# A change to a kernel

A Trainium2 kernel in raw Bass. Each change is traced through the code before it is run; then its result is given, and at the end why.

## The inputs

From the reference program:

~~~python
kernel_name = 'mk_hybrid_d1_jaxref_r8_f778f1'
~~~

The reference program's inputs, by name, type and shape:

~~~text
L0_attn_a_x: float32 [1, 1024, 256]
L0_attn_a_Win: float32 [12320, 256]
L0_attn_a_Wout: float32 [256, 2048]
L0_attn_a_A_log: float32 [32]
L0_attn_a_dt_bias: float32 [32]
L0_attn_a_conv_w_x: float32 [32, 64, 4]
L0_attn_a_conv_w_b: float32 [32, 128, 4]
L0_attn_a_conv_w_c: float32 [32, 128, 4]
L0_attn_b_in_proj_w: float32 [256, 1344]
L0_attn_b_conv_w: float32 [768, 4]
L0_attn_b_conv_b: float32 [768]
L0_attn_b_A_log: float32 [64]
L0_attn_b_D: float32 [64]
L0_attn_b_dt_bias: float32 [64]
L0_attn_b_norm_w: float32 [512]
L0_attn_b_out_proj_w: float32 [512, 256]
L0_ffn_wa: float32 [256, 16]
L0_ffn_rg: float32 [16, 256, 128]
L0_ffn_rgb: float32 [16, 128]
L0_ffn_rw1: float32 [16, 256, 128]
L0_ffn_rb1: float32 [16, 128]
L0_ffn_rw2: float32 [16, 128, 256]
L0_ffn_rb2: float32 [16, 256]
L0_ffn_sg: float32 [2, 256, 128]
L0_ffn_sgb: float32 [2, 128]
L0_ffn_sw1: float32 [2, 256, 128]
L0_ffn_sb1: float32 [2, 128]
L0_ffn_sw2: float32 [2, 128, 256]
L0_ffn_sb2: float32 [2, 256]
~~~

## The kernel

This version passes the check below. Parts that the changes do not touch are left out, as marked.

~~~python
from contextlib import ExitStack
import numpy as np
import concourse.bass as bass
from concourse import mybir
from concourse.alu_op_type import AluOpType as ALU
ACT = mybir.ActivationFunctionType
F32 = mybir.dt.float32
F32R = mybir.dt.float32r
AX_X = mybir.AxisListType.X
P = 128
T, D = 1024, 256
NC = T // P
KD = D // P
TAPS = 4
NS = 128
BANK = 512
HA, PA = 32, 64
PAIRS = HA * PA // P
GROUP = 2
HB, PB = 64, 8
WB = HB * PB
XT = WB // P
QUAD = 32
SUBS = QUAD // PB
E, F, SH = 16, 128, 2
EXPERTS = E + SH
SPLITS = 6
ARENA = 36600
DECAY_FLOOR = -105.0
QUANTUM = 1.5 * 2.0 ** 13
MASKED = -30000.0
class Mark:
    def __init__(self, sem, value):
        self.sem, self.value = sem, value
class Lane:
    def __init__(self, engine, sem):
        self.engine, self.sem, self.count, self.reached = engine, sem, 0, {}
    def wait(self, *marks):
        for m in flat(marks):
            if m.value > self.reached.get(m.sem.name, 0):
                self.engine.wait_ge(m.sem, m.value)
                self.reached[m.sem.name] = m.value
    def do(self, build, *after, mark=True):
        self.wait(*after)
        instruction = build(self.engine)
        if mark:
            instruction.then_inc(self.sem, 1)
            self.count += 1
        return self.last()
    def last(self):
        return Mark(self.sem, self.count)
    def then(self, build, *after):
        return self.do(build, self.last(), *after)
    def copy(self, stream, dst, src, *after):
        self.wait(*after)
        self.engine.dma_start(dst, src).then_inc(stream.sem, 16)
        stream.count += 16
        return Mark(stream.sem, stream.count)
def flat(marks):
    out = []
    for m in marks:
        out += flat(m) if isinstance(m, (list, tuple)) else [m]
    return [m for m in out if m is not None]
class Stream:
    def __init__(self, sem):
        self.sem, self.count = sem, 0
class Ring:
    def __init__(self, buffers):
        self.buffers, self.users, self.n = buffers, [[] for _ in buffers], 0
    def take(self):
        i = self.n % len(self.buffers)
        self.n += 1
        before, self.users[i] = self.users[i], []
        return self.buffers[i], before, self.users[i]
def spread(ap, n):
    return ap.unsqueeze(len(ap.shape)).to_broadcast([*ap.shape, n])
def hybrid_block(nc, io):
    with ExitStack() as ctx:
        def sb(name, shape, dtype=F32):
            return ctx.enter_context(nc.sbuf_tensor(name, shape, dtype))
        def sem(name):
            return ctx.enter_context(nc.semaphore(name))
        PE, AC, DV, PO, SP = (Lane(engine, sem(f"{name}_done")) for name, engine in (
            ("pe", nc.tensor), ("act", nc.scalar), ("dve", nc.vector), ("pool", nc.gpsimd), ("sp", nc.sync)))
        x = sb("x", [P, NC, D])
        v = sb("v", [P, NC, D])
        vT = sb("vT", [P, 2, KD, T], F32R)
        ident = sb("ident", [P, P])
        tri = sb("tri", [P, P])
        ones = sb("ones", [P, P])
        revidx = sb("revidx", [P, E])
        neghalf = sb("neghalf", [P, 2 * NC])
        bn6 = sb("bn6", [P, NC, 6])
        bn2 = sb("bn2", [P, NC, 2])
        rstd = sb("rstd", [P, NC])
        eps_rstd = sb("eps_rstd", [P, NC])
        bcast = [sb(f"bcast{i}", [P, T])[:, :] for i in range(4)]
        split = sb("split", [P, SPLITS, 2, KD, P], F32R)
        narrow = sb("narrow", [P, 2, KD, HB], F32R)
        arena = sb("arena", [P, ARENA])
        psum = ctx.enter_context(nc.psum_tensor("psum", [P, 8 * BANK], F32))
        wide = Ring([psum[:, 2 * i * BANK:(2 * i + 2) * BANK] for i in range(2)])
        work = Ring([psum[:, i * BANK:(i + 1) * BANK] for i in range(4, 8)])
        scratch_a = nc.dram_tensor("scratch_a", [HA, T], F32).ap()
        scratch_b = nc.dram_tensor("scratch_b", [HB, T], F32).ap()
        scratch_e = [nc.dram_tensor(f"scratch_e{i}", [E, T], F32).ap() for i in range(2)]
        streams = {}
        def stream(name):
            if name not in streams:
                streams[name] = Stream(sem(f"dma_{name}"))
            return streams[name]
        bcast_ring = Ring(list(range(len(bcast))))
        def load_rows(row, *after):
            i, before, users = bcast_ring.take()
            m = SP.copy(stream(f"bcast{i}"), bcast[i], row.to_broadcast([P, T]), before, *after)
            return bcast[i], m, users
        def join():
            marks = [L.last() for L in (PE, AC, DV, PO)] + [Mark(s.sem, s.count) for s in streams.values()]
            for L in (PE, AC, DV, PO, SP):
                L.wait(marks)
# ... lines 121 to 126 left out
        def layer_norm(m_in, before):
# ... lines 128 to 152 left out
            return [m_v], done
        def softplus(raw, n, dst, tmp, m):
            pos, e_, u, l = (tmp[i][:, 0:n] for i in range(4))
            DV.then(lambda e: e.tensor_scalar(pos, raw, 0.0, None, ALU.max), m)
            m = DV.then(lambda e: e.scalar_tensor_tensor(out=e_, in0=pos, scalar=-2.0, in1=raw, op0=ALU.mult, op1=ALU.add))
            m = AC.do(lambda e: e.activation(e_, e_, ACT.Exp), m)
            m = DV.do(lambda e: e.tensor_scalar(u, e_, 1.0, None, ALU.add), m)
            m_l = AC.do(lambda e: e.activation(l, u, ACT.Ln), m)
            DV.then(lambda e: e.scalar_tensor_tensor(out=e_, in0=u, scalar=-1.0, in1=e_, op0=ALU.add, op1=ALU.subtract))
            DV.then(lambda e: e.tensor_tensor(pos, pos, l, ALU.add), m_l)
            DV.then(lambda e: e.reciprocal(u, u), m_l)
            DV.then(lambda e: e.tensor_tensor(u, u, e_, ALU.mult))
            return DV.then(lambda e: e.tensor_tensor(dst, pos, u, ALU.subtract))
        def split_narrow(w, m_w, width):
            hi, lo = narrow[:, 0, :, 0:width], narrow[:, 1, :, 0:width]
            m = DV.do(lambda e: e.tensor_copy(hi, w), m_w, PE.last())
            return DV.do(lambda e: e.tensor_tensor(lo, w, hi.bitcast(F32), ALU.subtract), m)
        PRODUCTS = ((0, 0), (1, 0), (0, 1))
        def project_narrow(width, m_w, m_vT):
            bank, free, users = work.take()
            for c in range(NC):
                for n, (k, (i, j)) in enumerate((k, p) for k in range(KD) for p in PRODUCTS):
                    m = PE.do(lambda e: e.matmul(bank[:, c * width:(c + 1) * width], vT[:, j, k, c * P:(c + 1) * P],
                                                 narrow[:, i, k, 0:width], start=(n == 0), stop=(n == 3 * KD - 1)),
                              m_vT[c // 2], m_w, free, mark=(c == NC - 1))
            return bank, m, users
        def decays(H, raw, m_raw, a_log, m_alog, scratch, small):
            n = H * NC
            f = {}
            for i, name in enumerate(("dt", "t0", "t1", "t2", "t3", "hi", "lo", "cumhi", "cumlo", "tothi",
                                      "totlo", "wd", "dec")):
                f[name] = small[:, i, :]
            m = softplus(raw, n, f["dt"], [small[:, i, :] for i in range(1, 5)], m_raw)
            a = f["t0"]
            m_ea = AC.do(lambda e: e.activation(a_log, a_log, ACT.Exp), m_alog)
            DV.then(lambda e: e.scalar_tensor_tensor(out=a.rearrange("p (h c) -> p h c", c=NC),
                                                     in0=f["dt"].rearrange("p (h c) -> p h c", c=NC), scalar=-1.0,
                                                     in1=spread(a_log, NC), op0=ALU.mult, op1=ALU.mult), m_ea)
            DV.then(lambda e: e.tensor_scalar(a, a, DECAY_FLOOR, None, ALU.max))
            DV.then(lambda e: e.tensor_scalar(f["hi"], a, QUANTUM, None, ALU.add))
            DV.then(lambda e: e.tensor_scalar(f["hi"], f["hi"], QUANTUM, None, ALU.subtract))
            m = DV.then(lambda e: e.tensor_tensor(f["lo"], a, f["hi"], ALU.subtract))
            for lhs, m_lhs, src, dst in ((tri, m_tri, "hi", "cumhi"), (tri, m_tri, "lo", "cumlo"),
                                         (ones, m_ones, "hi", "tothi"), (ones, m_ones, "lo", "totlo")):
                bank, free, users = work.take()
                mp = PE.do(lambda e, lhs=lhs, src=src, bank=bank: e.matmul(bank[:, 0:n], lhs[:, :], f[src],
                                                                           start=True, stop=True), m, m_lhs, free)
                m_c = DV.do(lambda e, dst=dst, bank=bank: e.tensor_copy(f[dst], bank[:, 0:n]), mp)
                users.append(m_c)
                if dst == "cumhi":
                    bank, free, users = work.take()
                    for q in range(n // P):
                        mp = PE.do(lambda e, q=q, bank=bank: e.transpose(
                            bank[:, q * P:(q + 1) * P], f["cumhi"][:, q * P:(q + 1) * P], ident[:, :]), m_c, m_ident, free)
                    rows = f["t1"]
                    m_r = DV.do(lambda e, bank=bank: e.tensor_copy(rows, bank[:, 0:n]), mp)
                    users.append(m_r)
                    m_scr = SP.copy(stream("scratch"), scratch.rearrange("(q g) (c t) -> (g c) q t", q=n // P, c=NC),
                                    rows.rearrange("p (q t) -> p q t", t=P), m_r)
            AC.do(lambda e: e.activation(f["t2"], f["cumlo"], ACT.Exp), DV.last())
            m = AC.do(lambda e: e.activation(f["t3"], f["cumlo"], ACT.Exp, scale=-1.0))
            f["elo"], f["ehi"] = f["t2"], f["t0"]
            m_dtl = DV.then(lambda e: e.tensor_tensor(f["t3"], f["t3"], f["dt"], ALU.mult), m)
            f["dtl"] = f["t3"]
            AC.do(lambda e: e.activation(f["ehi"], f["cumhi"], ACT.Exp))
            DV.then(lambda e: e.tensor_tensor(f["wd"], f["tothi"], f["cumhi"], ALU.subtract))
            DV.then(lambda e: e.tensor_tensor(f["wd"], f["wd"], f["totlo"], ALU.add))
            m = DV.then(lambda e: e.tensor_tensor(f["dec"], f["tothi"], f["totlo"], ALU.add))
            AC.do(lambda e: e.activation(f["wd"], f["wd"], ACT.Exp), m)
            m = AC.do(lambda e: e.activation(f["dec"], f["dec"], ACT.Exp))
            return f, [m, m_dtl], m_scr
        def conv(tile_out, bank, m_pe, w, m_w, free, users, marks, bias=None):
            m = AC.do(lambda e: e.activation(tile_out, bank, ACT.Identity, scale=w[:, TAPS - 1:TAPS],
                                             bias=0.0 if bias is None else bias), m_pe, m_w, free)
            late_silu()
            for s in range(1, TAPS):
                yield
                m = DV.do(lambda e, s=s: e.scalar_tensor_tensor(
                    out=tile_out[:, s:T], in0=bank[:, 0:T - s], scalar=w[:, TAPS - 1 - s:TAPS - s],
                    in1=tile_out[:, s:T], op0=ALU.mult, op1=ALU.add), m, m_w)
            users.append(m)
            yield
            silus.append((tile_out, m, marks))
        silus = []
        def late_silu():
            for tile_out, m, marks in silus:
                marks.append(AC.do(lambda e: e.activation(tile_out, tile_out, ACT.Silu), m))
            silus.clear()
        split_ring = Ring([split[:, i] for i in range(SPLITS)])
        def split_tile(raw, m_raw):
            w, free, users = split_ring.take()
            m = AC.do(lambda e: e.copy(w[:, 0], raw), m_raw, free)
            m = PO.do(lambda e: e.tensor_tensor(w[:, 1], raw, w[:, 0].bitcast(F32), ALU.subtract), m, free)
            return w, m, users
        def product(bank, w, half, m_w, m_vT, free):
            for n, (k, (i, j)) in enumerate((k, p) for k in range(KD) for p in PRODUCTS):
                m = PE.do(lambda e: e.matmul(bank, w[:, i, k, :], vT[:, j, k, half * BANK:(half + 1) * BANK],
                                             start=(n == 0), stop=(n == 3 * KD - 1)),
                          m_w, m_vT, free, mark=(n == 3 * KD - 1))
            return m
        def project(w, m_w, w_users, m_vT):
            bank, free, users = wide.take()
            for half in range(2):
                m = product(bank[:, half * BANK:(half + 1) * BANK], w, half, m_w, m_vT, free)
            w_users.append(m)
            return bank, m, users
        class Arena:
            def __init__(self):
                self.at = 0
            def __call__(self, n):
                self.at += n
                assert self.at <= ARENA, self.at
                return arena[:, self.at - n:self.at]
        A = Arena()
        TILES = 6
        CONV = TILES - 1
        w_ring = Ring([A(KD * TILES * P).rearrange("p (k i m) -> p k i m", k=KD, i=TILES) for _ in range(2)])
        cv_ring = Ring([A(CONV * T).rearrange("p (i t) -> p i t", i=CONV) for _ in range(2)])
        z_ring = Ring([A(T) for _ in range(3)])
        cw = A(PAIRS * 5 * TAPS).rearrange("p (j i k) -> p j i k", i=5, k=TAPS)
        wdt = A(KD * HA).rearrange("p (k h) -> p k h", k=KD)
        dtb, alog = A(HA), A(HA)
        raw_a = A(HA * NC)
        small_a = A(13 * HA * NC).rearrange("p (i n) -> p i n", i=13)
        u_ring = Ring([(A(T).rearrange("p (c m) -> p c m", c=NC), A(T).rearrange("p (c m) -> p c m", c=NC))])
        bt_ring = Ring([A(T) for _ in range(2)])
        st_ring = Ring([A(NC * PA).rearrange("p (c m) -> p c m", c=NC) for _ in range(2)])
        y_ring = Ring([A(T).rearrange("p (c m) -> p c m", c=NC) for _ in range(2)])
        y2 = A(T)
        elo2 = A(HA * NC)
        gated = Ring([A(GROUP * T).rearrange("p (g t) -> p g t", g=GROUP) for _ in range(2)])
        wout_ring = Ring([A(GROUP * D).rearrange("p (g d) -> p g d", g=GROUP) for _ in range(2)])
        nrm = [A(2 * NC) for _ in range(2)]
        m_cw = SP.copy(stream("cw"), cw, io["conv_a"])
        m_wdt = SP.copy(stream("wdt"), wdt, io["wdt_a"])
        m_dtb = SP.copy(stream("dtb"), dtb, io["dtb_a"].to_broadcast([P, HA]))
        m_alog = SP.copy(stream("alog"), alog, io["alog_a"].to_broadcast([P, HA]))
        wq = {}
        def load_pair(j):
            w, before, users = w_ring.take()
            wq[j] = (w, SP.copy(stream(f"wa{j % 2}"), w, io["w_a"][j], before), users)
        load_pair(0)
        load_pair(1)
        m_zero = [PO.do(lambda e, b=b: e.memset(b[:, 0, :], 0.0)) for b in st_ring.buffers]
        _, m_vT = layer_norm(m_x, None)
        def project_dt(wdt, m_wdt, H, bias, m_bias, raw):
            m = split_narrow(wdt, m_wdt, H)
            bank, m, users = project_narrow(H, m, m_vT)
            m = DV.do(lambda e: e.tensor_tensor(raw.rearrange("p (h c) -> p h c", c=NC),
                                                bank[:, 0:H * NC].rearrange("p (c h) -> p h c", c=NC),
                                                spread(bias, NC), ALU.add), m, m_bias)
            users.append(m)
            return m
        m = project_dt(wdt, m_wdt, HA, dtb, m_dtb, raw_a)
        fa, m_fa, m_scr = decays(HA, raw_a, m, alog, m_alog, scratch_a, small_a)
        m = DV.then(lambda e: e.tensor_tensor(elo2, fa["elo"], fa["elo"], ALU.mult), m_fa)
        m_fa = [m_fa, DV.then(lambda e: e.tensor_scalar(elo2, elo2, 1.0 / PA, None, ALU.mult))]
        def fac(name, h):
            return fa[name][:, h * NC:(h + 1) * NC]
        conv_out, z_out, rows, heads_y, group = {}, {}, {}, {}, {}
        split_a = {}
        def split_weights(j, i):
            for n in range(len(split_a), min(j * TILES + i + SPLITS - 1, PAIRS * TILES)):
                jj, ii = n // TILES, n % TILES
                w, m_w, users = wq[jj]
                split_a[n] = split_tile(w[:, :, ii, :], m_w)
                if ii == TILES - 1:
                    users.append(split_a[n][1])
                    if jj + 2 < PAIRS:
                        load_pair(jj + 2)
            return split_a[j * TILES + i]
# ... lines 324 to 339 left out
        PROJECT_STEPS = 5 * CONV + 2
        def load_decays(j):
            for h in (2 * j, 2 * j + 1):
                rows[h] = load_rows(scratch_a[h:h + 1, :], m_scr)
        def exponents_head(h):
            buf, m, users = rows[h]
            r3 = buf.rearrange("p (c t) -> p c t", t=P)
            m = PO.do(lambda e: e.tensor_tensor(r3, r3, spread(fac("cumhi", h), P), ALU.subtract), m, m_fa)
            m = PO.do(lambda e: e.affine_select(out=r3, in_=r3, compare_op=ALU.is_ge, fill=MASKED, base=0,
                                                pattern=[[0, NC], [1, P]], channel_multiplier=-1), m)
            rows[h] = (buf, m, users)
        def decay_pair(j):
            for h in (2 * j, 2 * j + 1):
                buf, m, users = rows[h]
                rows[h] = (buf, AC.do(lambda e: e.activation(buf, buf, ACT.Exp), m), users)
        def unit(columns, n, after, evacuate):
            bank, free, users = work.take()
            for i in range(n):
                m = PE.do(columns(bank, i), after, free, mark=(i == n - 1))
            m = evacuate(bank, m)
            users.append(m)
            return m
        def transposes(src):
            return lambda bank, i: lambda e: e.transpose(bank[:, i * P:(i + 1) * P], src(i), ident[:, :])
        def chunk(ap, c):
            return ap[:, c * P:(c + 1) * P]
# ... lines 366 to 371 left out
                def evacuate(bank, m):
                    src = bank.rearrange("p (c m) -> p c m", c=4)
                    for g in range(2):
                        sl = slice(g * PA, (g + 1) * PA)
                        m = DV.do(lambda e: e.tensor_tensor(U[:, cs, sl], src[:, :, sl],
                                                            spread(fac("dtl", 2 * j + g)[:, cs], PA), ALU.mult),
                                  m, m_fa, u_free)
                    return m
# ... lines 380 to 387 left out
            def turn_b(g, q):
                s = head[g]
                if q == 0:
                    s["bt"], s["bt_free"], s["bt_users"] = bt_ring.take()
                    s["m_bt"] = []
                s["m_bt"].append(unit(
                    transposes(lambda i: chunk(out[:, 1 + g, :], 4 * q + i)), 4, [m_cv[1 + g], m_ident],
                    lambda bank, m: AC.do(lambda e: e.copy(s["bt"][:, q * BANK:(q + 1) * BANK], bank), m, s["bt_free"])))
            def mix(g, q):
                s = head[g]
                buf, m_e, _ = rows[2 * j + g]
                half = buf[:, q * BANK:(q + 1) * BANK]
                s.setdefault("m_m", []).append(unit(
                    lambda bank, i: lambda e: e.matmul(chunk(bank, i), chunk(out[:, 1 + g, :], 4 * q + i),
                                                       chunk(out[:, 3 + g, :], 4 * q + i), start=True, stop=True),
                    4, [m_cv[1 + g], m_cv[3 + g]],
                    lambda bank, m: DV.do(lambda e: e.tensor_tensor(half, bank, half, ALU.mult), m, m_e)))
# ... lines 405 to 530 left out
                def products(bank, i):
                    c, g = 2 * q + i // GROUP, i % GROUP
                    return lambda e: e.matmul(bank[:, (c % 2) * D:(c % 2 + 1) * D], gt[:, g, c * P:(c + 1) * P],
                                              wo[:, g, :], start=(g == 0), stop=(g == GROUP - 1))
# ... lines 535 to 542 left out
        SCAN_STEPS = 25
        def interleave(first, n_first, second, n_second):
            done = [0, 0]
            live = [first, second]
            while any(live):
                rate = [done[0] / n_first if live[0] else 9e9, done[1] / n_second if live[1] else 9e9]
                i = 0 if rate[0] <= rate[1] else 1
                if next(live[i], live) is live:
                    live[i] = None
                done[i] += 1
        def pair_steps(j):
            if j + 1 < PAIRS:
                load_decays(j + 1)
            for n, _ in enumerate(scan_pair(j)):
                if n in (9, 13) and j + 1 < PAIRS:
                    exponents_head(2 * (j + 1) + (n == 13))
                if n == 18 and j + 1 < PAIRS:
                    decay_pair(j + 1)
                yield
# ... lines 562 to 565 left out
        for _ in project_pair(0):
# ... lines 567 to 570 left out
        for _ in finish_pair(PAIRS - 1):
            pass
        for _ in project_out(len(full)):
            pass
        m_xa = [m_xa[c // 2] for c in range(NC)]
        join()
        def experts(n, m_in):
            G = Arena()
            wg_ring = Ring([tuple(G(KD * F).rearrange("p (k f) -> p k f", k=KD) for _ in range(2)) + (G(D),)
                            for _ in range(4)])
            wa = G(KD * E).rearrange("p (k e) -> p k e", k=KD)
            gb, ub = G(EXPERTS), G(EXPERTS)
            aff, key, one, comb, c2 = (G(NC * E).rearrange("p (e c) -> p e c", c=NC) for _ in range(5))
            m1, m2, km, den = (G(NC) for _ in range(4))
            combT = G(T)
            b2w = G(D)
            gate_ring = Ring([G(BANK) for _ in range(3)])
            hid_ring = Ring([G(BANK) for _ in range(3)])
            wq = {}
            order = list(range(E, EXPERTS)) + list(range(E))
            def load_expert(p):
                i = order[p]
                w, before, users = wg_ring.take()
                got = []
                for part, name in zip(w, ("wg", "wu", "wd")):
                    m = SP.copy(stream(f"{name}{p % 4}"), part, io[name][i], before)
                    got.append(m)
                wq[i] = (w, got, users)
            m_wa = SP.copy(stream("wa_e"), wa, io["wa_e"])
            m_gb = SP.copy(stream("gb"), gb, io["gb"])
            m_ub = SP.copy(stream("ub"), ub, io["ub"])
            m_b2 = SP.copy(stream("b2"), b2w[0:EXPERTS, :], io["b2"])
            for i in range(4):
                load_expert(i)
            m_v, m_vT = layer_norm(m_in, None)
            bank, m, users = project_narrow(E, split_narrow(wa, m_wa, E), m_vT)
            m = AC.do(lambda e: e.activation(aff, bank[:, 0:NC * E].rearrange("p (c e) -> p e c", c=NC), ACT.Exp,
# ... lines 608 to 611 left out
            def by_chunk(ap):
                return ap.rearrange("p e c -> p c e")
            def over_e(ap):
                return ap.unsqueeze(1).to_broadcast([P, E, NC])
            def first_best(src, best, onehot):
                DV.then(lambda e: e.tensor_reduce(best, by_chunk(src), AX_X, ALU.max))
                DV.then(lambda e: e.tensor_tensor(key, src, over_e(best), ALU.is_equal))
                DV.then(lambda e: e.tensor_tensor(by_chunk(key), by_chunk(key),
                                                  revidx[:, :].unsqueeze(1).to_broadcast([P, NC, E]), ALU.mult), m_rev)
                DV.then(lambda e: e.tensor_reduce(km, by_chunk(key), AX_X, ALU.max))
                DV.then(lambda e: e.tensor_tensor(onehot, key, over_e(km), ALU.is_equal))
# ... lines 623 to 626 left out
            DV.then(lambda e: e.tensor_tensor(c2, one, over_e(m2), ALU.mult))
            DV.then(lambda e: e.tensor_tensor(comb, comb, c2, ALU.add))
            DV.then(lambda e: e.tensor_tensor(den, m1, m2, ALU.add))
            DV.then(lambda e: e.reciprocal(den, den))
            m = DV.then(lambda e: e.tensor_tensor(comb, comb, over_e(den), ALU.mult))
# ... lines 632 to 634 left out
            users.append(m)
            m_scr = SP.copy(stream("scratch"), scratch_e[n].rearrange("e (c t) -> (e c) t", c=NC),
                            c2.rearrange("p e c -> p (e c)"), m)
            m = DV.do(lambda e: e.memset(combT[0:EXPERTS, :], 1.0))
            m_cT = SP.copy(stream("combT"), combT[0:E, :], scratch_e[n], m, m_scr)
            m_res = PO.do(lambda e: e.tensor_tensor(x[:, :, :], x[:, :, :], v[:, :, :], ALU.add), m_v)
            banks = [psum[:, i * BANK:(i + 1) * BANK] for i in range(8)]
            out_free = flat([work.users[i] for i in range(4)])
            up = Ring([(psum[:, 0:BANK], psum[:, BANK:2 * BANK]), (psum[:, 2 * BANK:3 * BANK], psum[:, 3 * BANK:4 * BANK])])
            up.users = [list(wide.users[0]), list(wide.users[1])]
            hidden, rowsof = {}, {}
            split_e = []
            def split_up(i):
                p = order.index(i)
                while len(split_e) < min(p + 3, EXPERTS):
                    (wg, wu, _), m_w, users = wq[order[len(split_e)]]
                    split_e.append((split_tile(wg, m_w), split_tile(wu, m_w)))
                    users.append(split_e[-1][1][1])
                return split_e[p]
            def up_half(i, half):
                (bg, bu), free, users = up.take()
                for bank, (w, m_w, w_users) in zip((bg, bu), split_up(i)):
                    m = product(bank, w, half, m_w, m_vT, free)
                    if half == 1:
                        w_users.append(m)
                gate, g_free, g_users = gate_ring.take()
                hid, h_free, h_users = hid_ring.take()
                m_g = AC.do(lambda e: e.activation(gate, bg, ACT.Gelu, bias=gb[:, i:i + 1]), m, m_gb, g_free)
                if i < E:
                    rb, m_rb, rb_users = rowsof[i]
                    m_g = PO.do(lambda e: e.tensor_tensor(gate, gate, rb[:, half * BANK:(half + 1) * BANK], ALU.mult),
                                m_g, m_rb)
                    rb_users.append(m_g)
                m = DV.do(lambda e: e.scalar_tensor_tensor(out=hid, in0=bu, scalar=ub[:, i:i + 1], in1=gate,
                                                           op0=ALU.add, op1=ALU.mult), m, m_g, m_ub, h_free)
                users += [m, m_g]
                g_users.append(m)
                hidden[i, half] = (hid, m, h_users)
            def out_cols(c):
                return psum[:, 4 * BANK + c * D:4 * BANK + (c + 1) * D]
            def down_half(i, half):
                (wg, wu, wd), m_w, w_users = wq[i]
                hid, m_h, h_users = hidden.pop((i, half))
                for c in range(4 * half, 4 * half + 4):
                    m = PE.do(lambda e, c=c: e.matmul(out_cols(c), hid[:, (c % 4) * P:(c % 4 + 1) * P], wd,
                                                      start=False, stop=(i == order[-1]), skip_group_check=True),
                              m_h, mark=(c % 4 == 3))
                h_users.append(m)
                if half == 1:
                    w_users.append(m)
                return m
            steps = [(i, half) for i in order for half in range(2)]
            for s, (i, half) in enumerate(steps):
                if half == 0:
                    p = order.index(i)
                    for nxt in order[p:p + 3]:
                        if nxt < E and nxt not in rowsof:
                            rowsof[nxt] = load_rows(scratch_e[n][nxt:nxt + 1, :], m_scr)
                up_half(i, half)
                if s == 2:
                    for c in range(NC):
                        PE.do(lambda e, c=c: e.matmul(out_cols(c), combT[0:EXPERTS, c * P:(c + 1) * P],
                                                      b2w[0:EXPERTS, :], start=(c % 2 == 0), stop=False,
                                                      skip_group_check=True), m_cT, m_b2, out_free)
                if s >= 2:
                    down_half(*steps[s - 2])
                if s >= 3 and s % 2 == 1 and s // 2 + 3 < len(order):
                    load_expert(s // 2 + 3)
            m_last = [down_half(*s) for s in steps[-2:]]
            m_out = []
            for q in range(4):
                m = DV.do(lambda e, q=q: e.tensor_tensor(
                    x[:, 2 * q:2 * q + 2, :], banks[4 + q].rearrange("p (c d) -> p c d", c=2),
                    x[:, 2 * q:2 * q + 2, :], ALU.add), m_last[q // 2], m_res)
                m_out += [m, m]
            join()
            return m_out
        m_x1 = experts(0, m_xa)
        B = Arena()
        w_ring = Ring([B(KD * P).rearrange("p (k m) -> p k m", k=KD) for _ in range(3)])
        cw = B(6 * TAPS).rearrange("p (i k) -> p i k", k=TAPS)
        cb, nw = B(6), B(XT)
        wdt = B(KD * HB).rearrange("p (k h) -> p k h", k=KD)
        dtb, alog, dskip = B(HB), B(HB), B(HB)
        xt = B(XT * T).rearrange("p (i t) -> p i t", i=XT)
        zc = B(XT * T).rearrange("p (i t) -> p i t", i=XT)
        u_padded = B(NC * 4 * SUBS * QUAD).rearrange("p (c j s w) -> p c j s w", c=NC, j=4, s=SUBS)
        early = u_padded.rearrange("p c j s w -> p (c j s w)")
        Bt, Ct, Bs = (early[:, i * T:(i + 1) * T] for i in range(3))
        ud_ring = Ring([early[:, 3 * T + i * WB:3 * T + (i + 1) * WB] for i in range(2)])
        G, intra = B(T), B(T)
        U = B(NC * WB).rearrange("p (c m) -> p c m", c=NC)
        Dx = B(NC * WB).rearrange("p (c m) -> p c m", c=NC)
        y = B(NC * WB).rearrange("p (c m) -> p c m", c=NC)
        st_ring = Ring([B(WB) for _ in range(2)])
        wout = B(XT * D).rearrange("p (i d) -> p i d", i=XT)
        ssq, rms = B(NC), B(NC)
        small_b = B(13 * HB * NC).rearrange("p (i n) -> p i n", i=13)
        raw_b = y.rearrange("p c m -> p (c m)")[:, 0:HB * NC]
        m_cw = SP.copy(stream("cw"), cw, io["conv_b"])
        m_cb = SP.copy(stream("cb"), cb, io["convbias_b"])
        m_nw = SP.copy(stream("nw"), nw, io["norm_b"])
        m_wdt = SP.copy(stream("wdt"), wdt, io["wdt_b"])
        m_dtb = SP.copy(stream("dtb"), dtb, io["dtb_b"].to_broadcast([P, HB]))
        m_alog = SP.copy(stream("alog"), alog, io["alog_b"].to_broadcast([P, HB]))
        m_dsk = SP.copy(stream("dskip"), dskip, io["d_b"].to_broadcast([P, HB]))
        m_wout = SP.copy(stream("wo"), wout, io["wout_b"])
        m_cw = DV.do(lambda e: e.tensor_scalar(cw, cw, 0.5, None, ALU.mult), m_cw)
        _, m_vT = layer_norm(m_x1, None)
        def project_b(i):
            while len(split_b) < min(i + 3, 6 + XT):
                n = len(split_b)
                w, before, users = w_ring.take()
                m_w = SP.copy(stream(f"wb{n % 3}"), w, io["w_b"][n], before)
                split_b.append(split_tile(w, m_w))
                users.append(split_b[-1][1])
            return project(*split_b[i], m_vT)
        split_b = []
        m = project_dt(wdt, m_wdt, HB, dtb, m_dtb, raw_b)
        fb, m_fb, m_scr = decays(HB, raw_b, m, alog, m_alog, scratch_b, small_b)
        m_cv = []
        for i, dst in enumerate([Bt, Ct] + [xt[:, q, :] for q in range(XT)]):
            bank, m, users = project_b(i)
            for _ in conv(dst, bank, m, cw[:, i, :], [m_cw, m_cb], None, users, m_cv, bias=cb[:, i:i + 1]):
                pass
        late_silu()
        m_z = []
        for q in range(XT):
            bank, m, users = project_b(6 + q)
            m = AC.do(lambda e, q=q, bank=bank: e.activation(zc[:, q, :], bank, ACT.Silu, scale=0.25), m)
            users.append(m)
            m_z.append(m)
        m_bs, m_g, m_u = [], [], []
        for q in range(2):
            bank, free, users = work.take()
            for c in range(4 * q, 4 * q + 4):
                m = PE.do(lambda e, c=c, bank=bank: e.transpose(bank[:, (c % 4) * P:(c % 4 + 1) * P],
                                                                Bt[:, c * P:(c + 1) * P], ident[:, :]), m_cv[0], free)
            m = AC.do(lambda e, q=q, bank=bank: e.copy(Bs[:, q * BANK:(q + 1) * BANK], bank), m)
            users.append(m)
            m_bs.append(m)
            bank, free, users = work.take()
            for c in range(4 * q, 4 * q + 4):
                m = PE.do(lambda e, c=c, bank=bank: e.matmul(bank[:, (c % 4) * P:(c % 4 + 1) * P],
                                                             Bt[:, c * P:(c + 1) * P], Ct[:, c * P:(c + 1) * P],
                                                             start=True, stop=True), m_cv[0:2], free)
            m = AC.do(lambda e, q=q, bank=bank: e.copy(G[:, q * BANK:(q + 1) * BANK], bank), m)
            users.append(m)
            m_g.append(m)
        g3 = G.rearrange("p (c t) -> p c t", t=P)
        m_g = PO.do(lambda e: e.affine_select(out=g3, in_=g3, compare_op=ALU.is_ge, fill=0.0, base=0,
                                              pattern=[[0, NC], [1, P]], channel_multiplier=-1), m_g)
        def per_head(name, c):
            return spread(fb[name].rearrange("p (h c) -> p h c", c=NC)[:, :, c], PB)
        def heads(ap):
            return ap.rearrange("p (h m) -> p h m", m=PB)
        for c in range(NC):
            bank, free, users = work.take()
            for i in range(XT):
                m = PE.do(lambda e, i=i, c=c, bank=bank: e.transpose(bank[:, i * P:(i + 1) * P],
                                                                     xt[:, i, c * P:(c + 1) * P], ident[:, :]),
                          m_cv[2 + i], free)
            m_t = m
            m = DV.do(lambda e, c=c, bank=bank: e.tensor_tensor(heads(U[:, c, :]), heads(bank), per_head("dtl", c),
                                                                ALU.mult), m_t, m_fb)
            m_u.append(m)
            m = DV.do(lambda e, c=c, bank=bank: e.tensor_tensor(heads(Dx[:, c, :]), heads(bank),
                                                                spread(dskip, PB), ALU.mult), m_t, m_dsk)
            users.append(m)
        m_y = []
        m_y.append(PO.do(lambda e: e.memset(y[:, 0, :], 0.0), m_fb))
        st_prev, m_st = None, None
        for c in range(NC - 1):
            (ud, ud_free, ud_users), (st, st_free, st_users) = ud_ring.take(), st_ring.take()
            m = PO.do(lambda e, c=c, ud=ud: e.tensor_tensor(heads(ud), heads(U[:, c, :]), per_head("wd", c), ALU.mult),
                      m_u[c], m_fb, ud_free)
            bank, free, users = work.take()
            m = PE.do(lambda e, c=c, ud=ud, bank=bank: e.matmul(bank, Bs[:, c * P:(c + 1) * P], ud,
                                                                start=True, stop=True), m, m_bs, free)
            ud_users.append(m)
            if c == 0:
                m_st = DV.do(lambda e, st=st, bank=bank: e.tensor_copy(st, bank), m, st_free)
            else:
                md = DV.do(lambda e, c=c, st=st, old=st_prev: e.tensor_tensor(heads(st), heads(old), per_head("dec", c),
                                                                             ALU.mult), m_st, st_free, m_fb)
                m_st = DV.do(lambda e, st=st, bank=bank: e.tensor_tensor(st, bank, st, ALU.add), m, md)
                st_prev_users.append(m_st)
            users.append(m_st)
            st_prev, st_prev_users = st, st_users
            bank, free, users = work.take()
            m = PE.do(lambda e, c=c, st=st, bank=bank: e.matmul(bank, Ct[:, (c + 1) * P:(c + 2) * P], st,
                                                                start=True, stop=True), m_st, m_cv[1], free)
            st_users.append(m)
            m = DV.do(lambda e, c=c, bank=bank: e.tensor_tensor(heads(y[:, c + 1, :]), heads(bank),
                                                                per_head("ehi", c + 1), ALU.mult), m, m_fb)
            users.append(m)
            m_y.append(m)
        spare = [xt[:, i, :] for i in range(XT)]
        spare += [v[:, i * 4:(i + 1) * 4, :].rearrange("p c d -> p (c d)") for i in range(2)]
        for buf in spare:
            bcast.append(buf)
            bcast_ring.buffers.append(len(bcast) - 1)
            bcast_ring.users.append([m_u, PE.last()])
        rows = {}
        AHEAD = len(bcast) - 4
        ON_POOL, OF = 8, 16
        by_turn = [16 * i + SUBS * j + s for i in range(XT) for s in range(SUBS) for j in range(4)]
        def load_head(h):
            rows[h] = load_rows(scratch_b[h:h + 1, :], m_scr)
        def exponents(h):
            buf, m, users = rows[h]
            cum = fb["cumhi"][:, h * NC:(h + 1) * NC]
            r3 = buf.rearrange("p (c t) -> p c t", t=P)
            if h * ON_POOL % OF < ON_POOL:
                m = PO.do(lambda e: e.tensor_tensor(r3, r3, spread(cum, P), ALU.subtract), m, m_fb)
                m = PO.do(lambda e: e.affine_select(out=r3, in_=r3, compare_op=ALU.is_ge, fill=MASKED, base=0,
                                                    pattern=[[0, NC], [1, P]], channel_multiplier=-1), m)
            else:
                for c in range(NC):
                    m = DV.do(lambda e: e.tensor_scalar(r3[:, c, :], r3[:, c, :], cum[:, c:c + 1], 0.0,
                                                        ALU.subtract, ALU.min), m, m_fb, mark=(c == NC - 1))
            rows[h] = (buf, m, users)
        def decay_head(h):
            buf, m, users = rows[h]
            rows[h] = (buf, AC.do(lambda e: e.activation(buf, buf, ACT.Exp), m), users)
        m_pad = PO.do(lambda e: e.memset(early, 0.0), m_y, PE.last(), DV.last())
        for n in range(AHEAD):
            load_head(by_turn[n])
        for n in range(3):
            exponents(by_turn[n])
        for n in range(2):
            decay_head(by_turn[n])
        m_yb = []
        pad_users, intra_users = [], []
        def pad(i):
            cs = slice(i * P, (i + 1) * P)
            src = U[:, :, cs].rearrange("p c (j s m) -> p c j s m", j=4, m=PB)
            for s in range(SUBS):
                m = AC.do(lambda e: e.copy(u_padded[:, :, :, s, s * PB:(s + 1) * PB], src[:, :, :, s, :]),
                          m_pad, m_u, pad_users)
            return m
        def finish_tile(i, pair, m, users):
            m = AC.do(lambda e: e.copy(intra, pair), m, intra_users)
            users.append(m)
            ws = slice(i * P, (i + 1) * P)
            for q in range(2):
                cs = slice(4 * q, 4 * q + 4)
                m_t = unit(transposes(lambda c: chunk(intra, 4 * q + c)), 4, [m, m_ident],
                           lambda bank, m: DV.do(lambda e: e.tensor_tensor(
                               y[:, cs, ws], bank.rearrange("p (c m) -> p c m", c=4), y[:, cs, ws], ALU.add), m, m_y))
            intra_users[:] = [PE.last()]
            for q in range(NC // 4):
                cs = slice(4 * q, 4 * q + 4)
                for c in range(4 * q, 4 * q + 4):
                    elo = fb["elo"].rearrange("p (h c) -> p h c", c=NC)[:, 16 * i:16 * (i + 1), c]
                    m = PO.do(lambda e: e.tensor_tensor(heads(y[:, c, ws]), heads(y[:, c, ws]), spread(elo, PB), ALU.mult), m_t)
                m = PO.do(lambda e: e.tensor_tensor(y[:, cs, ws], y[:, cs, ws], Dx[:, cs, ws], ALU.add), m)
            m_yb.append(m)
        late = None
        for n, h in enumerate(by_turn):
            i, s, j = n // 16, n // 4 % SUBS, n % 4
            if n % 16 == 0:
                m_up = pad(i)
                pair, free, p_users = wide.take()
                batch = []
            if n + AHEAD < HB:
                load_head(by_turn[n + AHEAD])
            if n + 3 < HB:
                exponents(by_turn[n + 3])
            if n + 2 < HB:
                decay_head(by_turn[n + 2])
            buf, m, users = rows.pop(h)
            m = DV.do(lambda e: e.tensor_tensor(buf, buf, G, ALU.mult), m, m_g)
            batch.append((buf, m, users))
# ... lines 909 to 967 left out
def kernel(**inputs):
# ... lines 969 to 971 left out
    def k_major(w):
        return w.reshape(KD, P, -1).transpose(1, 0, 2)
# ... lines 974 to 982 left out
    order = [wib[:, 2 * WB:2 * WB + NS], wib[:, 2 * WB + NS:2 * WB + 2 * NS]]
# ... lines 984 to 988 left out
    def up(routed, shared):
        return np.concatenate([routed, shared]).reshape(EXPERTS, KD, P, F).transpose(0, 2, 1, 3)
# ... lines 991 to 1020 left out
    io = {n: nc.dram_tensor(f"in_{n}", t.shape, F32, kind="ExternalInput").ap() for n, t in arrays.items()}
    io["out"] = nc.dram_tensor("out", (T, D), F32, kind="ExternalOutput").ap()
# ... lines 1023 to 1026 left out
~~~

## The check

Each version is built for the chip and then run in the instruction-level simulator with its race detector on. The run must end, and the outputs must be finite and agree with the reference within bounds. A version can fail by a data race, a semaphore race, a deadlock, NaN or inf, wrong values, a read of memory that it has not written, or a refusal by the build. The simulator fills memory that was never written with NaN and refuses most reads of bytes that still belong to an earlier tile.

## Change 1, to the kernel above

~~~diff
--- before.py
+++ after.py
@@ -24,8 +24,8 @@
 SUBS = QUAD // PB
 E, F, SH = 16, 128, 2
 EXPERTS = E + SH
-SPLITS = 6
-ARENA = 36600
+SPLITS = 5
+ARENA = 33200
 DECAY_FLOOR = -105.0
 QUANTUM = 1.5 * 2.0 ** 13
 MASKED = -30000.0
@@ -96,6 +96,8 @@
         eps_rstd = sb("eps_rstd", [P, NC])
         bcast = [sb(f"bcast{i}", [P, T])[:, :] for i in range(4)]
         split = sb("split", [P, SPLITS, 2, KD, P], F32R)
+        split_down = sb("split_down", [P, 3, 2, D], F32R)
+        split_hid = sb("split_hid", [P, 2, 2, BANK], F32R)
         narrow = sb("narrow", [P, 2, KD, HB], F32R)
         arena = sb("arena", [P, ARENA])
         psum = ctx.enter_context(nc.psum_tensor("psum", [P, 8 * BANK], F32))
@@ -176,7 +178,7 @@
                                                  narrow[:, i, k, 0:width], start=(n == 0), stop=(n == 3 * KD - 1)),
                               m_vT[c // 2], m_w, free, mark=(c == NC - 1))
             return bank, m, users
-        def decays(H, raw, m_raw, a_log, m_alog, scratch, small):
+        def decays(H, raw, m_raw, a_log, m_alog, scratch, small, skip=None, m_skip=None):
             n = H * NC
             f = {}
             for i, name in enumerate(("dt", "t0", "t1", "t2", "t3", "hi", "lo", "cumhi", "cumlo", "tothi",
@@ -212,6 +214,11 @@
             AC.do(lambda e: e.activation(f["t2"], f["cumlo"], ACT.Exp), DV.last())
             m = AC.do(lambda e: e.activation(f["t3"], f["cumlo"], ACT.Exp, scale=-1.0))
             f["elo"], f["ehi"] = f["t2"], f["t0"]
+            if skip is not None:
+                f["skip"] = f["lo"]
+                DV.then(lambda e: e.tensor_tensor(f["skip"].rearrange("p (h c) -> p h c", c=NC),
+                                                  f["t3"].rearrange("p (h c) -> p h c", c=NC), spread(skip, NC),
+                                                  ALU.mult), m, m_skip)
             m_dtl = DV.then(lambda e: e.tensor_tensor(f["t3"], f["t3"], f["dt"], ALU.mult), m)
             f["dtl"] = f["t3"]
             AC.do(lambda e: e.activation(f["ehi"], f["cumhi"], ACT.Exp))
@@ -278,7 +285,7 @@
         bt_ring = Ring([A(T) for _ in range(2)])
         st_ring = Ring([A(NC * PA).rearrange("p (c m) -> p c m", c=NC) for _ in range(2)])
         y_ring = Ring([A(T).rearrange("p (c m) -> p c m", c=NC) for _ in range(2)])
-        y2 = A(T)
+        y2 = v[:, 0:NC // 2, :].rearrange("p c d -> p (c d)")
         elo2 = A(HA * NC)
         gated = Ring([A(GROUP * T).rearrange("p (g t) -> p g t", g=GROUP) for _ in range(2)])
         wout_ring = Ring([A(GROUP * D).rearrange("p (g d) -> p g d", g=GROUP) for _ in range(2)])
@@ -585,7 +592,9 @@
             combT = G(T)
             b2w = G(D)
             gate_ring = Ring([G(BANK) for _ in range(3)])
-            hid_ring = Ring([G(BANK) for _ in range(3)])
+            hid_ring = Ring([G(BANK) for _ in range(2)])
+            hid2_ring = Ring([split_hid[:, i] for i in range(2)])
+            down_ring = Ring([split_down[:, i] for i in range(3)])
             wq = {}
             order = list(range(E, EXPERTS)) + list(range(E))
             def load_expert(p):
@@ -643,13 +652,17 @@
             up = Ring([(psum[:, 0:BANK], psum[:, BANK:2 * BANK]), (psum[:, 2 * BANK:3 * BANK], psum[:, 3 * BANK:4 * BANK])])
             up.users = [list(wide.users[0]), list(wide.users[1])]
             hidden, rowsof = {}, {}
-            split_e = []
+            split_e, split_d = [], {}
             def split_up(i):
                 p = order.index(i)
-                while len(split_e) < min(p + 3, EXPERTS):
-                    (wg, wu, _), m_w, users = wq[order[len(split_e)]]
+                while len(split_e) < min(p + 2, EXPERTS):
+                    (wg, wu, wd), m_w, users = wq[order[len(split_e)]]
                     split_e.append((split_tile(wg, m_w), split_tile(wu, m_w)))
-                    users.append(split_e[-1][1][1])
+                    w2, free, users2 = down_ring.take()
+                    m = AC.do(lambda e: e.copy(w2[:, 0], wd), m_w, free)
+                    m = PO.do(lambda e: e.tensor_tensor(w2[:, 1], wd, w2[:, 0].bitcast(F32), ALU.subtract), m, free)
+                    users.append(m)
+                    split_d[order[len(split_e) - 1]] = (w2, m, users2)
                 return split_e[p]
             def up_half(i, half):
                 (bg, bu), free, users = up.take()
@@ -669,16 +682,21 @@
                                                            op0=ALU.add, op1=ALU.mult), m, m_g, m_ub, h_free)
                 users += [m, m_g]
                 g_users.append(m)
-                hidden[i, half] = (hid, m, h_users)
+                hid2, free2, h2_users = hid2_ring.take()
+                m = DV.do(lambda e: e.tensor_copy(hid2[:, 0], hid), m, free2)
+                m = DV.do(lambda e: e.tensor_tensor(hid2[:, 1], hid, hid2[:, 0].bitcast(F32), ALU.subtract), m, free2)
+                h_users.append(m)
+                hidden[i, half] = (hid2, m, h2_users)
             def out_cols(c):
                 return psum[:, 4 * BANK + c * D:4 * BANK + (c + 1) * D]
             def down_half(i, half):
-                (wg, wu, wd), m_w, w_users = wq[i]
-                hid, m_h, h_users = hidden.pop((i, half))
+                w2, m_w, w_users = split_d[i]
+                hid2, m_h, h_users = hidden.pop((i, half))
                 for c in range(4 * half, 4 * half + 4):
-                    m = PE.do(lambda e, c=c: e.matmul(out_cols(c), hid[:, (c % 4) * P:(c % 4 + 1) * P], wd,
-                                                      start=False, stop=(i == order[-1]), skip_group_check=True),
-                              m_h, mark=(c % 4 == 3))
+                    for n, (iw, ih) in enumerate(PRODUCTS):
+                        m = PE.do(lambda e: e.matmul(out_cols(c), hid2[:, ih, (c % 4) * P:(c % 4 + 1) * P], w2[:, iw],
+                                                     start=False, stop=(i == order[-1] and n == 2), skip_group_check=True),
+                                  m_h, m_w, mark=(c % 4 == 3 and n == 2))
                 h_users.append(m)
                 if half == 1:
                     w_users.append(m)
@@ -724,7 +742,6 @@
         ud_ring = Ring([early[:, 3 * T + i * WB:3 * T + (i + 1) * WB] for i in range(2)])
         G, intra = B(T), B(T)
         U = B(NC * WB).rearrange("p (c m) -> p c m", c=NC)
-        Dx = B(NC * WB).rearrange("p (c m) -> p c m", c=NC)
         y = B(NC * WB).rearrange("p (c m) -> p c m", c=NC)
         st_ring = Ring([B(WB) for _ in range(2)])
         wout = B(XT * D).rearrange("p (i d) -> p i d", i=XT)
@@ -751,7 +768,7 @@
             return project(*split_b[i], m_vT)
         split_b = []
         m = project_dt(wdt, m_wdt, HB, dtb, m_dtb, raw_b)
-        fb, m_fb, m_scr = decays(HB, raw_b, m, alog, m_alog, scratch_b, small_b)
+        fb, m_fb, m_scr = decays(HB, raw_b, m, alog, m_alog, scratch_b, small_b, dskip, m_dsk)
         m_cv = []
         for i, dst in enumerate([Bt, Ct] + [xt[:, q, :] for q in range(XT)]):
             bank, m, users = project_b(i)
@@ -788,6 +805,7 @@
             return spread(fb[name].rearrange("p (h c) -> p h c", c=NC)[:, :, c], PB)
         def heads(ap):
             return ap.rearrange("p (h m) -> p h m", m=PB)
+        m_y0 = []
         for c in range(NC):
             bank, free, users = work.take()
             for i in range(XT):
@@ -798,11 +816,13 @@
             m = DV.do(lambda e, c=c, bank=bank: e.tensor_tensor(heads(U[:, c, :]), heads(bank), per_head("dtl", c),
                                                                 ALU.mult), m_t, m_fb)
             m_u.append(m)
-            m = DV.do(lambda e, c=c, bank=bank: e.tensor_tensor(heads(Dx[:, c, :]), heads(bank),
-                                                                spread(dskip, PB), ALU.mult), m_t, m_dsk)
+            m = DV.do(lambda e, c=c, bank=bank: e.tensor_tensor(heads(y[:, c, :]), heads(bank), per_head("skip", c),
+                                                                ALU.mult), m_t, m_fb)
             users.append(m)
+            m_y0.append(m)
         m_y = []
-        m_y.append(PO.do(lambda e: e.memset(y[:, 0, :], 0.0), m_fb))
+        m_y.append(m_y0[0])
+        part_ring = Ring([intra[:, i * WB:(i + 1) * WB] for i in range(2)])
         st_prev, m_st = None, None
         for c in range(NC - 1):
             (ud, ud_free, ud_users), (st, st_free, st_users) = ud_ring.take(), st_ring.take()
@@ -825,9 +845,12 @@
             m = PE.do(lambda e, c=c, st=st, bank=bank: e.matmul(bank, Ct[:, (c + 1) * P:(c + 2) * P], st,
                                                                 start=True, stop=True), m_st, m_cv[1], free)
             st_users.append(m)
-            m = DV.do(lambda e, c=c, bank=bank: e.tensor_tensor(heads(y[:, c + 1, :]), heads(bank),
-                                                                per_head("ehi", c + 1), ALU.mult), m, m_fb)
+            part, p_free, p_users = part_ring.take()
+            m = DV.do(lambda e: e.tensor_tensor(heads(part), heads(bank), per_head("ehi", c + 1), ALU.mult),
+                      m, m_fb, p_free)
             users.append(m)
+            m = PO.do(lambda e: e.tensor_tensor(y[:, c + 1, :], y[:, c + 1, :], part, ALU.add), m, m_y0[c + 1])
+            p_users.append(m)
             m_y.append(m)
         spare = [xt[:, i, :] for i in range(XT)]
         spare += [v[:, i * 4:(i + 1) * 4, :].rearrange("p c d -> p (c d)") for i in range(2)]
@@ -865,7 +888,7 @@
         for n in range(2):
             decay_head(by_turn[n])
         m_yb = []
-        pad_users, intra_users = [], []
+        pad_users, intra_users = [], [m_y]
         def pad(i):
             cs = slice(i * P, (i + 1) * P)
             src = U[:, :, cs].rearrange("p c (j s m) -> p c j s m", j=4, m=PB)
@@ -888,7 +911,6 @@
                 for c in range(4 * q, 4 * q + 4):
                     elo = fb["elo"].rearrange("p (h c) -> p h c", c=NC)[:, 16 * i:16 * (i + 1), c]
                     m = PO.do(lambda e: e.tensor_tensor(heads(y[:, c, ws]), heads(y[:, c, ws]), spread(elo, PB), ALU.mult), m_t)
-                m = PO.do(lambda e: e.tensor_tensor(y[:, cs, ws], y[:, cs, ws], Dx[:, cs, ws], ALU.add), m)
             m_yb.append(m)
         late = None
         for n, h in enumerate(by_turn):
~~~

### Trace

1. The hunks, in order.
- `SPLITS` goes 6 to 5 and `ARENA` 36600 to 33200.
- `split_down` [P, 3, 2, D] and `split_hid` [P, 2, 2, BANK], both F32R, are new in SBUF.
- `decays` gains `skip, m_skip` and writes `f["skip"]` over `f["lo"]`.
- `y2` becomes a view of `v[:, 0:4, :]`.
- `hid_ring` goes from 3 buffers to 2. `hid2_ring` (2) and `down_ring` (3) are new.
- `split_up` looks ahead p + 2 instead of p + 3 and also splits `wd`.
- `up_half` splits `hid` into `hid2`.
- `down_half` does three F32R products per chunk instead of one F32 product.
- `Dx` is removed. `y` is seeded from `per_head("skip", c)`, and the inter-chunk term goes through `part`, a half of `intra`, added on Pool. `intra_users` starts as `[m_y]`.
- The `Dx` add in `finish_tile` is removed.

2. Space. The total per partition is close to the limit, so it is summed in bytes.
- x, v and vT: 8192 + 8192 + 16384 = 32768.
- ident, tri and ones: 1536. The small tensors: 448. bcast: 16384. Running total 51136.
- split: 5 x 2048 = 10240. narrow: 1024. arena: 132800. split_down: 6144. split_hid: 8192. Total 209536.
- The old total was 210848. The Trainium skill's SBUF page gives about 208 KiB usable (212992), so it fits, and by more than before.
- Arena A: 3072 + 10240 + 3072 + 320 + 64 + 64 + 256 + 3328 + 2048 + 2048 + 1024 + 2048 + 256 + 4096 + 1024 + 32 = 32992, under 33200.
- Arena B without `Dx`: 32370 in the printed lines, also under 33200.

3. `SPLITS = 5` in the first phase. `split_weights` runs n up to current + 3. That tile takes slot (cur + 3) % 5, last held by cur - 2. `project` appends to `w_users`, and by then that projection has been issued. `project_pair` is left out, but the printed bound leaves one slot spare, as the old one did.

4. `split_up` slots. At expert position p, half 0, the tiles of p + 1 take indices 2p + 2 and 2p + 3. These reuse 2p - 3 and 2p - 2, which are `wu` of p - 2 and `wg` of p - 1. Both halves of p - 1 were issued at s = 2p - 1, and `if half == 1: w_users.append(m)` recorded them. The slots are guarded.

5. `down_ring`. At s = 2p the slot for p + 1 is the one of p - 2. Its last `down_half` ran at s = 2(p - 1) + 1 = 2p - 1 and appended its mark there. So `free` holds the PE mark, and both the ACT copy and the Pool subtract wait for it. `wd` is released to `load_expert` by the Pool mark. That Pool instruction waits on the ACT copy, which waits on all three DMA marks. Three slots are enough here.

6. `hid2_ring`. The question is whether two slots cover the distance between producer and consumer. The loop reads `up_half(i, half)` first, then `if s >= 2: down_half(*steps[s - 2])`.
- s = 0: `hid2_ring.take()` gives slot 0 and an empty user list L0. DV writes the hi and lo halves. No `down_half` is issued.
- s = 1: slot 1, user list L1. No `down_half` is issued.
- s = 2: `up_half` takes slot 0 again (n = 2, 2 % 2 = 0). `before` is L0. The only line that appends to it is `h_users.append(m)` in `down_half`, and for step 0 that call has not run yet. `free2` is therefore empty when `self.wait(*after)` flattens it.
- DV then issues `tensor_copy(hid2[:, 0], hid)` and the subtract into slot 0. Only after this are the PE matmuls of `down_half(*steps[0])` emitted, and they read `split_hid[:, 0]`.

7. Whether some other wait orders that pair.
- The PE reads wait on `m_h`, the DV mark of step 0, and on `m_w`, a Pool mark. Neither is later than the DV write of step 2.
- The step-2 `product` calls wait for the `up` ring entry's step-0 users `[m, m_g]`, which are also older.
- DV at step 2 waits for PE's product mark, the Gelu on ACT and, for routed experts, Pool. All of these precede the `down_half` of step 0 in PE's stream, so none says that those reads have finished.
- The engines are independent queues and synchronise only through semaphores, as the Trainium skill's architecture page states. DV's write and PE's read of the same bytes are unordered.
- A middle trip, s = 17: slot 1 was last used at s = 15, and `down_half` of step 15 is emitted after `up_half` of step 17. The fault is the same.
- The last trip, s = 35: slot 1 is overwritten before `down_half(*steps[33])`. Steps 34 and 35 drain afterwards and are not overwritten.
- Three slots would be needed at this distance. The old `hid_ring` had three because PE read it directly. The new `hid_ring` of two is safe, since its reader is DV and `h_users.append(m)` comes at once.

8. Operands of the new `down_half`. The stationary operand is [P, 128] F32R, the moving operand [P, 256] F32R, and the output is half of one bank. The bias matmul opens each bank at even c, before the first `down_half`. hi and lo are both written as F32R before the read. These are legal.

9. `f["skip"]` over `lo`. The `totlo` matmul reads `lo`, and the DV copy of `totlo` waited for that matmul before the skip write. `t3` is read after `m` and before `dtl` overwrites it. Multiplying by `elo` at the end cancels exp(-cumlo), so the algebra holds.

10. `y` and `part`. The seed `y[:, c, :]` is a DV write, and the Pool add waits on `m` and `m_y0[c + 1]`. The `part` reuse waits on `p_users`. `intra` is first reused after `[m_y]`. `raw_b` under `y[:, 0, :]` is consumed before `m_fb`.

11. `y2` in `v`. The shape is [P, 1024], as before. Its uses lie in left-out lines, so nothing is concluded about them.

12. Weighing. The `hid2_ring` overwrite of step 6 has no ordering on any schedule and recurs at every step from s = 2. The forecast is that the race detector reports DV writing `split_hid` against PE reading it in `experts`. Wrong values would be the consequence if the check went further. No earlier certain fault appears in the printed lines.

Verdict before the run: it fails with a data race (chance of passing: 3 in 100).

### Result

The version failed with a data race.

~~~text
RaceCondition: Single-core race (core 0)
WRITE(split_hid) without proper synchronization with prior op READ(split_hid) which is PE instruction #2965, but this WRITE is only synchronized with PE instructions through #2955.
Prior Instruction I-7116 :  PE Matmult out=[dt.float32@psum_set+2048:[[4096, 128], [1, 256]]] in=[dt.float32r@split_down_set+256:[[1536, 128], [1, 256]], dt.float32r@split_hid_set:[[2048, 128], [1, 128]]] start_tensor_calc=False stop_tensor_calc=False tile_size=(128, 128) tile_position=(0, 0) 
Current Instruction I-7101 : DVE TensorCopy wait:S[dve_done]>=857 out=[dt.float32r@split_hid_set:[[2048, 128], [1, 512]]] in=[dt.float32@arena_set+6628:[[33200, 128], [1, 512]]]  update:S[dve_done]++1
~~~

## Trying a fix

Steps 6 and 7 found this: PE #2965 is the step-0 `down_half` read of `split_hid`, and the DVE TensorCopy I-7101 overwrites slot 0 at s = 2, synchronised with PE only through #2955. The read must be emitted, and its mark recorded, before the slot is taken. A third slot exceeds step 2's budget of about 208 KiB, so the order changes.

~~~diff
--- before.py
+++ after.py
@@ -709,5 +709,4 @@
                         if nxt < E and nxt not in rowsof:
                             rowsof[nxt] = load_rows(scratch_e[n][nxt:nxt + 1, :], m_scr)
-                up_half(i, half)
                 if s == 2:
                     for c in range(NC):
@@ -717,4 +716,5 @@
                 if s >= 2:
                     down_half(*steps[s - 2])
+                up_half(i, half)
                 if s >= 3 and s % 2 == 1 and s // 2 + 3 < len(order):
                     load_expert(s // 2 + 3)
~~~

From s = 2 on, `down_half` of step s - 2 appends its PE mark before `up_half` takes the same slot, so `free2` carries it. Those matmuls need only older DV and Pool work, so no cycle arises. The bias matmuls still open the banks first; their `m_cT` chain was emitted before the loop. Space is unchanged. What remains is a fault hidden later, such as the left-out uses of `y2`, or a value bound. Chance of passing: 88 in 100.

The patched version passed the check.

The run confirms that emitting `down_half` before `up_half` closes the race in the simulator; the patched version was not run on a chip. It cures the fault and keeps every hunk of the change. It changes PE's order: the products of step s now queue behind `down_half` of step s - 2. "A third slot exceeds step 2's budget of about 208 KiB" holds only while `ARENA` stays 33200; with 32992 the total is 212800.

## Why change 1 failed

The deciding rule is that a slot may be rewritten only where its earlier readers are ordered before the write; the message states the missing ordering. Before the change `hid_ring` had three slots, so slot 0 came back at s = 3, after step 0's `down_half` had appended its mark at s = 2.

A chip could be harmed too. The Trainium skill's architecture page says that engines synchronise only through semaphores and calls unsynced access a real hazard, so step 0's operand could be replaced before PE reads it.

The trace in hindsight. Steps 6 and 7 decided it and hold. The byte total 209536 and the arena sums 32992 and 32370 recount correctly from the printed lines. Step 4 misdates one issue: half 0 of p - 1 was issued at s = 2p - 2, and only half 1 at s = 2p - 1; its conclusion stands. Step 7's count of three slots holds for the emission order it traced; with the reader emitted first, two are enough. Step 3 leans partly on the left-out `project_pair`, and step 11 left `y2` in `v` open; the patched version keeps both, so the check found no fault there, though that settles nothing about a chip.

To carry over. When a change adds a ring between a producer and a consumer that runs some steps behind, list the emission order inside one step and check that the slot's last reader has already appended its mark when `take()` is called, or that some other wait orders that reader before the rewrite. With the producer emitted first and the reader two steps behind, two slots are one too few.
